# A change to a kernel

A Trainium2 kernel in raw Bass. Each change is traced through the code before it is run; then its result is given, and at the end why.

## The inputs

From the reference program:

~~~python
kernel_name = 'mk_adaln_d1_jaxref_r8_cbb38b'
_drawn_inputs = setup_inputs
def setup_inputs(seed: int=0):
    np.random.seed(seed)
    _w = jnp.asarray
    def _L0_attn_setup():
        import jax, jax.numpy as jnp
        import numpy as np
        import math
        D = 128
        H = 16
        HEAD_D = D // H
        T = 256
        B = 4
        key = jax.random.key(seed)
        k1, k2, k3 = jax.random.split(key, 3)
        x = jax.random.normal(k1, (B, T, D), dtype=jnp.float32)
        w_attn = jax.random.normal(k2, (D, D + 2 * HEAD_D), dtype=jnp.float32) * (1.0 / math.sqrt(D))
        w_proj = jax.random.normal(k3, (D, D), dtype=jnp.float32) * (1.0 / math.sqrt(D))
        return {'x': x, 'w_attn': w_attn, 'w_proj': w_proj}
    _L0_attn_in = _L0_attn_setup()
    def _L0_ffn_setup():
        import jax, jax.numpy as jnp
        import numpy as np
        B, S, D, H, E, K = (2, 128, 128, 64, 16, 4)
        HS = 2 * H
        def silu(z):
            return z * jax.nn.sigmoid(z)
        key = jax.random.key(seed)
        ks = jax.random.split(key, 8)
        sc = lambda fan_in: 1.0 / np.sqrt(fan_in)
        x = jax.random.normal(ks[0], (B, S, D), jnp.float32)
        gate_w = jax.random.normal(ks[1], (E, D), jnp.float32) * sc(D)
        ws_in = jax.random.normal(ks[2], (D, HS), jnp.float32) * sc(D)
        vs_in = jax.random.normal(ks[3], (D, HS), jnp.float32) * sc(D)
        ws_out = jax.random.normal(ks[4], (HS, D), jnp.float32) * sc(HS)
        e_win = jax.random.normal(ks[5], (E, D, H), jnp.float32) * sc(D)
        e_vin = jax.random.normal(ks[6], (E, D, H), jnp.float32) * sc(D)
        e_wout = jax.random.normal(ks[7], (E, H, D), jnp.float32) * sc(H)
        return {'x': x, 'gate_w': gate_w, 'ws_in': ws_in, 'vs_in': vs_in, 'ws_out': ws_out, 'e_win': e_win, 'e_vin': e_vin, 'e_wout': e_wout}
    _L0_ffn_in = _L0_ffn_setup()
    _L0_c = _w((lambda *s: np.random.randn(*s).astype(np.float32) * 0.05)(2, 128))
    _L0_wmod = _w((lambda *s: np.random.randn(*s).astype(np.float32) * 0.05)(128, 6 * 128) * 128 ** (-0.5))
    _d = {'L0_attn_x': _L0_attn_in['x'], 'L0_attn_w_attn': _L0_attn_in['w_attn'], 'L0_attn_w_proj': _L0_attn_in['w_proj'], 'L0_ffn_gate_w': _L0_ffn_in['gate_w'], 'L0_ffn_ws_in': _L0_ffn_in['ws_in'], 'L0_ffn_vs_in': _L0_ffn_in['vs_in'], 'L0_ffn_ws_out': _L0_ffn_in['ws_out'], 'L0_ffn_e_win': _L0_ffn_in['e_win'], 'L0_ffn_e_vin': _L0_ffn_in['e_vin'], 'L0_ffn_e_wout': _L0_ffn_in['e_wout'], 'L0_c': _L0_c, 'L0_wmod': _L0_wmod}
    _x0 = _d['L0_attn_x']
    _d['L0_attn_x'] = jax.random.normal(jax.random.fold_in(jax.random.key(seed), 1), (2, 1024, 128), dtype=_x0.dtype)
    del _x0
    return _d
def setup_inputs(seed=0):
    import zlib
    import numpy as np
    out = dict(_drawn_inputs(seed))
    spreads = {}
    factors = {}
    for name, (base, spread) in spreads.items():
        noise = np.random.default_rng([zlib.crc32(name.encode()), seed]).standard_normal(out[name].shape)
        drawn = base * np.exp(spread * noise) if base else spread * noise
        out[name] = jnp.asarray(drawn.astype(out[name].dtype))
    for name, factor in factors.items():
        out[name] = (out[name] * factor).astype(out[name].dtype)
    return out
~~~

## The kernel

This version passes the check below. Parts that the changes do not touch are left out, as marked.

~~~python
import concourse.bass as bass
from concourse import mybir
from contextlib import ExitStack
def adaln_attention_moe_kernel(nc, x_d, w_attn_d, w_proj_d, gate_d, ws_in_d, vs_in_d, ws_out_d,
                               e_win_d, e_vin_d, e_wout_d, c_d, wmod_d, out_d):
    f32, bf16, f32r = mybir.dt.float32, mybir.dt.bfloat16, mybir.dt.float32r
    ALU, ACT, AX = mybir.AluOpType, mybir.ActivationFunctionType, mybir.AxisListType
    B, T, D = x_d.shape
    P = 128
    HD = (w_attn_d.shape[1] - D) // 2
    H = D // HD
    E, _, F = e_win_d.shape
    TOPK = 4
    TB = T // P
    NU = B * TB
    CH = 4 * P
    NC = B * T // CH
    CB = T // CH
    G = 4
    HG = H // G
    GORDER = (0, 2, 1, 3)
    SCALE = float(HD) ** -0.5
    EPS = 1e-5
    LOW = -3.0e38
    NS, NM, NPB = 3, 3, 3
    FC = E * F // P
    EC = P // F
    Q = 64
    HH = H // 2
    NPAIR = HH // 2
    PRODUCTS = ((0, 2), (0, 1), (1, 1), (0, 0), (1, 0), (2, 0))
    KROWS = len(PRODUCTS) * HD
    MROWS, SROWS = 2 * KROWS, 2 * KROWS + 4
    LO_ROWS, MID_ROWS = HD, 3 * HD
    CHUNKS = [c for half in range(CB) for c in range(half, NC, CB)]
    LAST = CHUNKS[-1]
    order = [u for c in CHUNKS for u in (range(4 * c + 3, 4 * c - 1, -1) if c == LAST else range(4 * c, 4 * c + 4))]
    place = {u: p for p, u in enumerate(order)}
    turn_of = {c: i for i, c in enumerate(CHUNKS)}
    jobs = []
    for u in order:
# ... lines 42 to 54 left out
    STEP = 0.87
    MAX_LEAD, MAX_RATE = 9.0, 0.74
    SPACE = {"shift": 1.3, "oT": 1.7, "yT": 1.2, "proj": 1.4, "h2": 1.6, "route": 1.3, "combT": 1.3, "turn": 1.5,
             "hT": 1.6, "q0": 2.6, "q1": 2.6, "k": 2.6, "v": 1.2, "gated": 0.0}
    RANK = ("shift", "proj", "yT", "oT", "hT", "q0", "q1", "k", "v", "h2", "route", "combT", "turn", "down")
# ... lines 60 to 107 left out
    def emit(x):
        plan.append(x)
        then(x)
    def maxes():
        while vins and vins[0][0] <= st["now"]:
            emit(vins.pop(0)[1])
        while st["job"] < len(jobs) and st["spent"] <= st["now"] * MAX_RATE + MAX_LEAD:
            one_max()
    def one_max():
        j = st["job"]
        st["job"] += 1
        st["spent"] += 0.07 + 0.565 * jobs[j][5] * jobs[j][7] / CH
        plan.append(("max", j))
        if j == last_job[jobs[j][0]]:
            emit(("split_max", jobs[j][0]))
# ... lines 123 to 146 left out
    def step(cost):
        st["now"] += cost
        maxes()
        others()
    c0, c1 = CHUNKS[0], CHUNKS[1]
# ... lines 152 to 157 left out
    def through_shift(u):
        while st["job"] <= last_job[u]:
            one_max()
        while ("shift", u) not in plan:
            x = next(x for x in smalls if x[1] == ("shift", u))
            smalls.remove(x)
            emit(x[1])
# ... lines 165 to 206 left out
    at, use, uses = {}, {}, [0] * 4
# ... lines 208 to 218 left out
    q_no = {x[1]: n for n, x in enumerate(x for x in plan if x[0] == "q0")}
# ... lines 220 to 223 left out
    with ctx:
        def sb(name, shape, dt):
            return ctx.enter_context(nc.sbuf_tensor(name, shape, dt))
        def sem(name):
            return ctx.enter_context(nc.semaphore(name))
        xs = sb("xs", [P, NU, D], f32)
        xn = sb("xn", [P, 2, 4, D], f32)
        hT = sb("hT", [P, NC, CH], f32)
        w_attn = sb("w_attn", [P, D + 2 * HD], f32)
# ... lines 233 to 245 left out
        wk = sb("wk", [P, P], f32)
        rowno, colno = sb("rowno", [P, 1], f32), sb("colno", [P, Q, 2], f32)
        has_mid, has_lo, is_one = sb("has_mid", [P, 1], f32), sb("has_lo", [P, 1], f32), sb("is_one", [P, 1], f32)
        k_hi_part = sb("k_hi_part", [P, CH], bf16)
        k_rest = sb("k_rest", [P, CH], f32)
        k_mid_part = sb("k_mid_part", [P, CH], bf16)
# ... lines 252 to 258 left out
        mv = sb("mv", [P, NU, 2], f32)
        neg_half = sb("neg_half", [P, 4], f32)
        rstd = sb("rstd", [P, NU], f32)
        qp = [sb(f"qp{i}", [Q, 2, CH, 2], bf16) for i in range(3)]
        q_left = sb("q_left", [Q, CH, 2], f32)
        qa = sb("qa", [P, B, NPAIR, 2 * T], bf16)
        k_all = sb("k_all", [P, CH], bf16)
        ka = sb("ka", [P, 2, B, T], bf16)
        in_group = sb("in_group", [P, 4], f32)
        va = sb("va", [P, NU, 32], f32)
        mn = sb("mn", [P, 2, 2, 2, 2, NPAIR], f32)
        shift = sb("shift", [P, 2, 4, 2, NPAIR], bf16)
        shiftT = sb("shiftT", [32, 2, P], bf16)
        pr = sb("pr", [P, NPB, G, CH], f32)
        osb = sb("osb", [P, 2, CH], f32)
        rec = sb("rec", [P, 2, H], f32)
        y = sb("y", [P, 2, D], f32)
        yT = sb("yT", [P, 2, P], f32)
        ident = sb("ident", [P, P], f32)
        identb = sb("identb", [P, P], bf16)
        onehot = sb("onehot", [P, Q, 2], bf16)
        tri = sb("tri", [P, Q], bf16)
        SENT = E + TOPK
        eg = sb("eg", [P, NU, SENT], f32)
        rest = sb("rest", [P, 4, SENT], f32)
        top = sb("top", [P, 4, 8], f32)
        tsum = sb("tsum", [P, 2, 4], f32)
        fT = sb("fT", [P, CH], f32)
        res = sb("res", [P, 2, 4, D], f32)
        comb_d = nc.dram_tensor("comb_rows", [NC, E, CH], f32, kind="Internal").ap()
        bank = [ctx.enter_context(nc.psum_tensor(f"bank{i}", [P, CH], f32)) for i in range(8)]
        s_bank, m_bank, o_bank = bank[0:NS], bank[NS:NS + NM], bank[6]
        small = [bank[7], o_bank, bank[1], bank[2]]
        x_in = [sem(f"x_in{c}") for c in range(NC)]
        w_attn_in, w_proj_in, c_in, wmod_in, gate_in = (sem("w_attn_in"), sem("w_proj_in"), sem("c_in"), sem("wmod_in"),
                                                        sem("gate_in"))
        q_in = [sem(f"q_in{c}") for c in range(NC)]
        shift_in = [sem(f"shift_in{u}") for u in range(NU)]
        consts, wk_ready, rows_ready, cleared = sem("consts"), sem("wk_ready"), sem("rows_ready"), sem("cleared")
        tri_ready, picker_ready = sem("tri_ready"), sem("picker_ready")
        dve, pool = sem("dve"), sem("pool")
        stats_ready, rstd_ready, xn_ready = sem("stats_ready"), sem("rstd_ready"), sem("xn_ready")
        c_exp, csil_ready, gs_ready, projg_ready = sem("c_exp"), sem("csil_ready"), sem("gs_ready"), sem("projg_ready")
        small_ready = [sem(f"small_ready{i}") for i in range(4)]
        small_read = [sem(f"small_read{i}") for i in range(4)]
        q_hi, k_hi, q_parts, k_mid, k_left, k_done = (
            sem("q_hi"), sem("k_hi"), sem("q_parts"), sem("k_mid"), sem("k_left"),
            sem("k_done"))
        s_ready, s_read, m_ready, m_read = sem("s_ready"), sem("s_read"), sem("m_ready"), sem("m_read")
        max_split, masked = sem("max_split"), sem("masked")
        pv_done, evac_done = sem("pv_done"), sem("evac_done")
        x1_stats, share_ready, sent_ready = sem("x1_stats"), sem("share_ready"), sem("sent_ready")
        w_in, up_split, h2_parts = sem("w_in"), sem("up_split"), sem("h2_parts")
# ... lines 312 to 314 left out
        out_sent = [sem(f"out_sent{c}") for c in range(NC)]
        block = ctx.enter_context(nc.Block())
        @block.sync
        def _(sp):
            xv = x_d.rearrange("b (t p) d -> p (b t) d", p=P)
            sp.dma_start(xs[:, 4 * c0:4 * c0 + 4, :], xv[:, 4 * c0:4 * c0 + 4, :]).then_inc(x_in[c0], 16)
            sp.dma_start(w_attn[:, :], w_attn_d).then_inc(w_attn_in, 16)
            for c in CHUNKS[1:]:
                sp.dma_start(xs[:, 4 * c:4 * c + 4, :], xv[:, 4 * c:4 * c + 4, :]).then_inc(x_in[c], 16)
            sp.dma_start(gate_w[:, :], gate_d).then_inc(gate_in, 16)
            sp.dma_start(w_proj[:, :], w_proj_d).then_inc(w_proj_in, 16)
            for x in plan:
                kind = x[0]
                if kind == "q_rest" and x[2]:
                    c = x[1]
                    b, t0 = c // CB, c % CB * CH
                    sp.wait_ge(q_hi, 2 * q_no[c] + 2)
                    for i in range(3):
                        if i == 1:
                            sp.wait_ge(q_parts, q_no[c] + 1)
                        for n in range(len(PRODUCTS)):
                            if PRODUCTS[n][0] == i:
                                for hf in range(2):
                                    r = KROWS * hf + n * HD
                                    sp.dma_start(qa[r:r + HD, b, :, 2 * t0:2 * t0 + 2 * CH],
                                                 qp[i][32 * hf:32 * hf + 32, q_no[c] % 2, :, :]).then_inc(q_in[c], 16)
                elif kind == "fetch":
                    for i, w_d in enumerate((e_win_d, e_vin_d)):
                        sp.dma_start(sl[:, 2 * i:2 * i + 2, :].rearrange("p s (e f) -> p (s e) f", f=F),
                                     w_d.rearrange("e d f -> d e f")).then_inc(w_in, 16)
                    sp.dma_start(w_out[:, 1:, :], e_wout_d.rearrange("(c s) f d -> (s f) c d", s=EC)).then_inc(w_in, 16)
                    sp.dma_start(sl[:, 4, 0:P], ws_in_d).then_inc(w_in, 16)
                    sp.dma_start(sl[:, 4, P:2 * P], vs_in_d).then_inc(w_in, 16)
                    sp.dma_start(w_out[:, 0, :], ws_out_d).then_inc(w_in, 16)
                elif kind == "shift":
                    u = x[1]
                    b, t = u // TB, u % TB
                    sp.wait_ge(small_read[at[x]], use[x] + 1)
                    for hf in range(2):
                        for a in range(2):
                            r, s = MROWS + 2 * hf, 8 * (2 * hf + a)
                            q0 = 2 * (t * P + Q * a)
                            sp.dma_start(qa[r:r + 2, b, :, q0:q0 + 2 * Q],
                                         shiftT[s:s + 8, place[u] % 2, :]).then_inc(shift_in[u], 16)
                elif kind == "combT" and x[1] != LAST:
                    c = x[1]
                    sp.wait_ge(small_read[at[x]], use[x] + 1)
                    sp.dma_start(comb_d[c], combT[:, turn_of[c] % 2, :]).then_inc(comb_out[c], 16)
                elif kind == "spread":
                    c = x[1]
                    sp.wait_ge(comb_out[c], 16)
                    if turn_of[c]:
                        sp.wait_ge(gated_up, FC * turn_of[c])
                    rows = comb_d[c].rearrange("(f s) t -> s f t", s=EC)
                    for s in range(EC):
                        sp.dma_start(comb_wide[F * s:F * s + F, :, :],
                                     rows[s].unsqueeze(0).broadcast_to([F, FC, CH])).then_inc(comb_in[c], 16)
                elif kind == "turn":
                    c = x[1]
                    ov = out_d.rearrange("b (t p) d -> p (b t) d", p=P)
                    sp.wait_ge(small_read[at[x]], use[x] + 1)
                    sp.dma_start(ov[:, 4 * c:4 * c + 4, :], res[:, turn_of[c] % 2, :, :]).then_inc(out_sent[c], 16)
            for c in range(NC):
                sp.wait_ge(out_sent[c], 16)
        @block.gpsimd
        def _(gp):
            steps = [0]
            def own(ins):
                steps[0] += 1
                ins.then_inc(pool, 1)
                gp.wait_ge(pool, steps[0])
            def split(hi, lo, whole, done):
                own(gp.tensor_copy(hi, whole))
                gp.tensor_tensor(lo, whole, hi, ALU.subtract).then_inc(done, 1)
            gp.iota(rowno[:, :], pattern=[[0, 1]], base=0, channel_multiplier=1,
                    allow_small_or_imprecise_dtypes=True).then_inc(rows_ready, 1)
            gp.memset(wk[:, :], 0.0).then_inc(cleared, 1)
            gp.memset(neg_half[:, :], -0.5).then_inc(pool, 1)
            steps[0] += 1
            own(gp.memset(ident[:, :], 0.0))
            gp.affine_select(out=ident[:, :], in_=ident[:, :], compare_op=ALU.not_equal, fill=1.0, base=0,
                             pattern=[[-1, P]], channel_multiplier=1).then_inc(consts, 1)
            for x in plan:
                kind = x[0]
                if kind in ("norm", "norm2"):
# ... lines 400 to 403 left out
                    else:
                        gp.wait_ge(x1_stats, 4 * turn_of[c] + 4)
                    own(gp.tensor_scalar(rstd[:, us], mv[:, us, 1], EPS, None, ALU.add))
                    gp.tensor_tensor(rstd[:, us], rstd[:, us], neg_half[:, :], ALU.pow).then_inc(rstd_ready, 1)
                    k = norm_no[x]
                    if x not in (("norm", c0), ("norm2", LAST)):
# ... lines 410 to 413 left out
                        for i in range(4):
                            u = 4 * c + i
                            ins = gp.tensor_scalar(xn[:, k % 2, i, :], xs[:, u, :], mv[:, u, 0:1], rstd[:, u:u + 1],
                                                   ALU.subtract, ALU.mult)
                        ins.then_inc(xn_ready, 1)
                    if x == ("norm", c0):
                        gp.iota(colno[:, :, :], pattern=[[1, Q], [0, 2]], base=0, channel_multiplier=0,
                                allow_small_or_imprecise_dtypes=True).then_inc(rows_ready, 1)
                        own(gp.memset(va[:, :, :], 0.0))
                        gp.memset(va[:, :, HD:HD + 1], 1.0).then_inc(cleared, 1)
                        gp.wait_ge(consts, 1)
                        gp.tensor_copy(identb[:, :], ident[:, :]).then_inc(consts, 1)
                        own(gp.tensor_scalar(in_group[:, 2:3], rowno[:, :], float(MROWS), None, ALU.is_ge))
                        own(gp.tensor_scalar(in_group[:, 3:4], rowno[:, :], float(MROWS + 2), None, ALU.is_lt))
                        own(gp.tensor_tensor(in_group[:, 2:3], in_group[:, 2:3], in_group[:, 3:4], ALU.mult))
                        own(gp.tensor_scalar(in_group[:, 3:4], rowno[:, :], float(KROWS), None, ALU.is_lt))
                        own(gp.tensor_tensor(in_group[:, 0:1], in_group[:, 2:3], in_group[:, 3:4], ALU.add))
                        gp.tensor_scalar(in_group[:, 1:2], in_group[:, 0:1], -1.0, 1.0, ALU.mult, ALU.add
                                         ).then_inc(rows_ready, 1)
                elif kind == "cond":
                    gp.wait_ge(small_read[at[x]], use[x] + 1)
                    own(gp.tensor_scalar(mod[:, 4, :], mod[:, 4, :], 1.0, None, ALU.add))
                    own(gp.tensor_scalar(gs[:, 1, :], mod[:, 5, :], 0.0, 2.0, ALU.is_ge, ALU.mult))
                    own(gp.tensor_scalar(gs[:, 1, :], gs[:, 1, :], -1.0, None, ALU.add))
                    own(gp.tensor_tensor(gs[:, 0, :], mod[:, 5, :], gs[:, 1, :], ALU.mult))
                    own(gp.tensor_scalar(gs[:, 0, :], gs[:, 0, :], 0.25, None, ALU.max))
                    gp.tensor_tensor(gs[:, 0, :], gs[:, 0, :], gs[:, 1, :], ALU.mult).then_inc(gs_ready, 1)
                elif kind == "gates":
                    gp.wait_ge(small_read[at[x]], use[x] + 1)
                    own(gp.tensor_scalar(gw[:, 1, :, :], gw[:, 0, :, :], 0.0, 2.0, ALU.is_ge, ALU.mult))
                    own(gp.tensor_scalar(gw[:, 1, :, :], gw[:, 1, :, :], -1.0, None, ALU.add))
                    own(gp.tensor_tensor(gw[:, 0, :, :], gw[:, 0, :, :], gw[:, 1, :, :], ALU.mult))
# ... lines 446 to 448 left out
                    gp.tensor_tensor(w_projg[:, :, :], gw[:, 0, :, :], w_proj[:, :].unsqueeze(1).broadcast_to([P, B, D]),
                                     ALU.mult).then_inc(projg_ready, 1)
                elif kind == "q_rest" and x[1] != c0 and x[2]:
                    c = x[1]
                    k = q_no[c]
                    gp.wait_ge(small_read[at["q0", c]], use["q0", c] + 1)
                    gp.wait_ge(small_read[at["q1", c]], use["q1", c] + 1)
                    own(gp.tensor_copy(qp[1][:, k % 2, :, :], q_left[:, :, :]))
                    gp.tensor_tensor(qp[2][:, k % 2, :, :], q_left[:, :, :], qp[1][:, k % 2, :, :], ALU.subtract
                                     ).then_inc(q_parts, 1)
                elif kind == "k_mid" and x[1] != c0:
                    c = x[1]
                    gp.wait_ge(k_mid, q_no[c] + 1)
                    gp.wait_ge(k_done, q_no[c])
                    gp.tensor_tensor(k_all[:, :], k_rest[:, :], k_mid_part[:, :], ALU.subtract).then_inc(k_left, 1)
                elif kind == "picker":
                    gp.memset(eg[:, :, E:SENT], -1.0).then_inc(pool, 1)
                    steps[0] += 1
                    own(gp.memset(picker[:, :, :], 0.0))
                    for i in range(1, TOPK):
                        ins = gp.memset(eg[:, :, E + i:E + i + 1], -1.0 - i)
# ... lines 470 to 481 left out
                elif kind == "h2_split":
# ... lines 483 to 485 left out
                    if turn_of[c] >= 2:
                        gp.wait_ge(m_ready, in_m["vin", CHUNKS[turn_of[c] - 2], FC] + 1)
                    split(hT_parts[:, k, 0, :], hT_parts[:, k, 1, :], hT[:, c, :], h2_parts)
                elif kind == "gate":
                    c, f = x[1:]
                    gp.wait_ge(comb_in[c], 32)
                    gp.wait_ge(s_read, in_s["hin", c, f] + 1)
                    gp.tensor_tensor(sl[:, f, :], sl[:, f, :], comb_wide[:, f - 1, :], ALU.mult).then_inc(gated_up, 1)
                elif kind == "scores":
                    n, g = x[1:]
# ... lines 496 to 503 left out
        def _(act):
            act.dma_start(cT[:, :], c_d.rearrange("b d -> d b"), allow_slow_non_contiguous=True).then_inc(c_in, 16)
            act.dma_start(wmod[:, :, :], wmod_d.rearrange("k (j d) -> k j d", j=6)).then_inc(wmod_in, 16)
            for x in plan:
# ... lines 508 to 522 left out
                elif kind in ("q0", "q1"):
# ... lines 524 to 526 left out
                    if k >= 2:
                        act.wait_ge(q_in[CHUNKS[k - 2]], 12 * 16)
                    act.activation(qp[0][:, k % 2, :, int(kind[1])], small[at[x]][0:Q, :], ACT.Copy).then_inc(q_hi, 1)
                elif kind == "k":
                    c = x[1]
                    k = q_no[c]
                    act.wait_ge(small_ready[at[x]], use[x] + 1)
                    act.wait_ge(rows_ready, 4)
                    if k:
                        act.wait_ge(small_read[at["k", CHUNKS[k - 1]]], use["k", CHUNKS[k - 1]] + 1)
                    act.activation(k_hi_part[:, :], small[at[x]][:, :], ACT.Copy, scale=has_mid[:, :]).then_inc(k_hi, 1)
                elif kind == "k_mid":
                    c = x[1]
                    k = q_no[c]
                    act.wait_ge(small_read[at["k", c]], use["k", c] + 1)
                    if k:
                        act.wait_ge(k_left, k)
                    act.activation(k_mid_part[:, :], k_rest[:, :], ACT.Copy, scale=has_lo[:, :]).then_inc(k_mid, 1)
                elif kind == "shift":
                    u = x[1]
# ... lines 547 to 582 left out
                elif kind == "combT":
                    c = x[1]
                    act.wait_ge(small_ready[at[x]], use[x] + 1)
                    if turn_of[c] >= 2:
                        act.wait_ge(comb_out[CHUNKS[turn_of[c] - 2]], 16)
                    act.activation(combT[:, turn_of[c] % 2, :], small[at[x]][0:E, :], ACT.Copy).then_inc(small_read[at[x]], 1)
                elif kind == "gated":
                    c = x[1]
                    d = ("down", c)
                    act.wait_ge(small_ready[at[d]], use[d] + 1)
                    act.activation(fT[:, :], small[at[d]][:, :], ACT.Copy, scale=gs[:, 0, c // CB:c // CB + 1]
                                   ).then_inc(small_read[at[d]], 1)
        @block.vector
        def _(v):
            steps = [0]
            def own(ins):
                steps[0] += 1
                ins.then_inc(dve, 1)
                v.wait_ge(dve, steps[0])
            for x in plan:
                kind = x[0]
                if kind == "stats":
                    c = x[1]
                    v.wait_ge(x_in[c], 16)
                    for u in range(4 * c, 4 * c + 4):
                        steps[0] += 1
                        v.bn_stats(stat6[:, u, :], xs[:, u, :]).then_inc(dve, 1)
                    v.wait_ge(dve, steps[0])
                    for u in range(4 * c, 4 * c + 4):
# ... lines 612 to 624 left out
                elif kind == "silu":
# ... lines 626 to 628 left out
                    own(v.tensor_tensor(csil[:, 3, :], cT[:, :], csil[:, 2, :], ALU.mult))
                    v.tensor_copy(csil_wide[:, :, :], csil[:, 3, :].unsqueeze(2).broadcast_to([P, B, P])
                                  ).then_inc(csil_ready, 1)
                elif kind == "cond":
                    v.wait_ge(w_attn_in, 16)
                    for s in range(2):
                        for hf in range(2):
                            ins = v.tensor_copy(
                                wq[:, Q * s + 32 * hf:Q * s + 32 * hf + 32].rearrange("p (d r) -> p d r", r=NPAIR),
                                w_attn[:, 64 * hf:64 * hf + 64].rearrange("p (r s d) -> p s d r", s=2, d=HD)[:, s])
                    ins.then_inc(wk_ready, 1)
                    v.wait_ge(cleared, 1)
                    v.tensor_copy(wk[:, 0:MROWS].rearrange("p (x d) -> p x d", d=HD),
                                  w_attn[:, D:D + HD].unsqueeze(1).broadcast_to([P, MROWS // HD, HD])
                                  ).then_inc(wk_ready, 1)
                    v.wait_ge(small_ready[at[x]], use[x] + 1)
                    own(v.tensor_copy(mod[:, :, :], small[at[x]][:, 0:6 * B].rearrange("p (j b) -> p j b", b=B)))
                    v.tensor_scalar(mod[:, 1, :], mod[:, 1, :], 1.0, None, ALU.add).then_inc(small_read[at[x]], 1)
                    v.wait_ge(rows_ready, 2)
                    v.tensor_scalar(onehot[:, :, :], colno[:, :, :], rowno[:, 0:1], None, ALU.is_equal)
                    v.tensor_scalar(tri[:, :], colno[:, :, 0], rowno[:, 0:1], LOW, ALU.is_gt, ALU.mult).then_inc(tri_ready, 1)
                    v.wait_ge(rows_ready, 3)
                    v.wait_ge(tri_ready, 1)
                    own(v.tensor_scalar(has_mid[:, :], rowno[:, :], float(KROWS), -float(KROWS), ALU.is_ge, ALU.mult))
                    own(v.tensor_tensor(rowno[:, :], rowno[:, :], has_mid[:, :], ALU.add))
                    v.tensor_scalar(has_mid[:, :], rowno[:, :], float(MID_ROWS), None, ALU.is_lt)
                    v.tensor_scalar(has_lo[:, :], rowno[:, :], float(LO_ROWS), None, ALU.is_lt)
                    v.tensor_scalar(is_one[:, :], rowno[:, :], float(KROWS), None, ALU.is_ge).then_inc(rows_ready, 1)
                elif kind == "gates":
                    v.wait_ge(small_ready[at[x]], use[x] + 1)
                    v.tensor_copy(gateT[:, :], small[at[x]][:, B * D:B * D + E])
                    v.tensor_copy(gw[:, 0, :, :], small[at[x]][:, 0:B * D].rearrange("p (b d) -> p b d", b=B)
                                  ).then_inc(small_read[at[x]], 1)
                elif kind == "q_rest":
# ... lines 663 to 670 left out
                    if c == c0 and s:
                        v.wait_ge(small_read[at["q0", c]], use["q0", c] + 1)
                        v.wait_ge(small_read[at[q]], use[q] + 1)
                        own(v.tensor_copy(qp[1][:, k % 2, :, :], q_left[:, :, :]))
                        v.tensor_tensor(qp[2][:, k % 2, :, :], q_left[:, :, :], qp[1][:, k % 2, :, :], ALU.subtract
                                        ).then_inc(q_parts, 1)
                elif kind == "k_rest":
                    c = x[1]
                    k = q_no[c]
                    v.wait_ge(k_hi, k + 1)
                    if k:
                        v.wait_ge(k_left, k)
                    v.scalar_tensor_tensor(k_rest[:, :], small[at["k", c]][:, :], is_one[:, :], k_hi_part[:, :],
                                           ALU.add, ALU.subtract).then_inc(small_read[at["k", c]], 1)
                elif kind == "k_mid" and x[1] == c0:
                    v.wait_ge(k_mid, 1)
                    v.tensor_tensor(k_all[:, :], k_rest[:, :], k_mid_part[:, :], ALU.subtract).then_inc(k_left, 1)
                elif kind == "k_set":
                    c = x[1]
                    b, t0 = c // CB, c % CB * CH
                    v.wait_ge(k_left, q_no[c] + 1)
                    for hf in range(2):
                        ins = v.tensor_scalar(ka[:, hf, b, t0:t0 + CH], k_all[:, :], in_group[:, hf:hf + 1], None, ALU.mult)
                    ins.then_inc(k_done, 1)
                elif kind == "v":
                    c = x[1]
                    v.wait_ge(small_ready[at[x]], use[x] + 1)
                    v.wait_ge(cleared, 2)
                    v.tensor_copy(va[:, 4 * c:4 * c + 4, 0:HD], small[at[x]][:, 0:4 * HD].rearrange("p (t d) -> p t d", d=HD)
                                  ).then_inc(small_read[at[x]], 1)
                elif kind == "max":
                    u, a, part, hf, r, n, k0, w, m = jobs[x[1]]
                    k = in_m[x]
                    v.wait_ge(m_ready, k + 1)
                    if x[1] and jobs[x[1] - 1][0] != u and place[u] >= 2:
                        v.wait_ge(max_split, place[u] - 1)
                    v.tensor_reduce(mn[:, place[u] % 2, part, hf, a, r:r + n],
                                    m_bank[k % NM][:, 0:n * w].rearrange("p (n w) -> p n w", w=w), AX.X, ALU.max, negate=True
                                    ).then_inc(m_read, 1)
                elif kind == "split_max":
# ... lines 711 to 719 left out
                    own(v.tensor_copy(shift[:, s, :, 0, :], whole))
                    v.tensor_tensor(shift[:, s, :, 1, :], whole, shift[:, s, :, 0, :], ALU.subtract).then_inc(max_split, 1)
                elif kind == "oT":
                    u = x[1]
# ... lines 724 to 731 left out
                    v.tensor_tensor(y[:, p, :].rearrange("p (g h d) -> p h g d", h=HG, g=G), o[:, :, :, 0:HD],
                                    r.unsqueeze(3).broadcast_to([P, HG, G, HD]), ALU.mult).then_inc(small_read[at[x]], 1)
                elif kind == "proj":
                    u = x[1]
                    v.wait_ge(small_ready[at[x]], use[x] + 1)
                    v.tensor_tensor(xs[:, u, :], xs[:, u, :], small[at[x]][:, 0:D], ALU.add).then_inc(small_read[at[x]], 1)
                    v.wait_ge(small_read[at[x]], use[x] + 1)
                    own(v.bn_stats(stat6[:, u, :], xs[:, u, :]))
                    v.bn_aggr(mv[:, u, :], stat6[:, u, :]).then_inc(x1_stats, 1)
                elif kind == "pick":
# ... lines 742 to 760 left out
                    v.tensor_tensor(eg[:, us, 0:E], rest[:, :, 0:E], tsum[:, 1, :].unsqueeze(2).broadcast_to([P, 4, E]),
                                    ALU.mult).then_inc(share_ready, 1)
                elif kind == "comb":
                    c, f = x[1:]
                    k = in_m[x]
                    v.wait_ge(s_read, in_s["hin", c, f] + 1)
                    v.wait_ge(m_ready, k + 1)
                    v.tensor_tensor(sl[:, f, :], sl[:, f, :], m_bank[k % NM][:, :], ALU.mult).then_inc(m_read, 1)
                elif kind == "vin":
                    c, f = x[1:]
# ... lines 771 to 775 left out
                    else:
                        v.wait_ge(gated_up, gate_no["gate", c, f] + 1)
                    v.wait_ge(m_ready, k + 1)
                    v.tensor_tensor(sl[:, f, :], sl[:, f, :], m_bank[k % NM][:, :], ALU.mult).then_inc(m_read, 1)
                elif kind == "turn":
                    c = x[1]
                    p = turn_of[c]
                    v.wait_ge(small_ready[at[x]], use[x] + 1)
                    if p >= 2:
                        v.wait_ge(out_sent[CHUNKS[p - 2]], 16)
                    v.tensor_tensor(res[:, p % 2, :, :], small[at[x]][:, :].rearrange("p (t d) -> p t d", d=D),
                                    xs[:, 4 * c:4 * c + 4, :], ALU.add).then_inc(small_read[at[x]], 1)
        @block.tensor
        def _(pe):
            def mm(out, lhsT, rhs, start=True, stop=True):
                return pe.matmul(out, lhsT, rhs, start=start, stop=stop, skip_group_check=True)
            def small_free(x):
                if use[x]:
                    pe.wait_ge(small_read[at[x]], use[x])
            PARTS = ((0, 0), (1, 0), (0, 1))
            pe.wait_ge(consts, 1)
            for x in plan:
# ... lines 798 to 820 left out
                elif kind in ("q0", "q1"):
# ... lines 822 to 824 left out
                    pe.wait_ge(wk_ready, 1)
                    mm(small[at[x]][0:Q, :], wq[:, Q * s:Q * s + Q], hT[:, c, :]).then_inc(small_ready[at[x]], 1)
                elif kind == "k":
                    c = x[1]
                    pe.wait_ge(wk_ready, 2)
                    small_free(x)
                    mm(small[at[x]][:, :], wk[:, :], hT[:, c, :]).then_inc(small_ready[at[x]], 1)
                elif kind == "v":
                    c = x[1]
# ... lines 834 to 837 left out
                elif kind == "max":
# ... lines 839 to 841 left out
                    if x[1] == 0:
                        pe.wait_ge(tri_ready, 1)
                    if x[1] == 0 or jobs[x[1] - 1][0] // 4 != u // 4:
                        pe.wait_ge(q_in[u // 4], 12 * 16)
                        pe.wait_ge(k_done, q_no[u // 4] + 1)
                    if k >= NM:
                        pe.wait_ge(m_read, k - NM + 1)
                    to = m_bank[k % NM][:, 0:n * w].rearrange("p (n w) -> p n w", w=w)
                    q0 = t * P + Q * a
                    for i in range(n):
                        ins = mm(to[:, i, :], qa[0:MROWS, b, r + i, 2 * q0:2 * q0 + 2 * Q],
                                 ka[0:MROWS, hf, b, k0:k0 + w], stop=not m)
                    if m:
                        ins = mm(to[:, :, w - Q:w], onehot[:, :, :].rearrange("p q s -> p (q s)"),
                                 tri[:, :].unsqueeze(1).broadcast_to([P, n, Q]), start=False)
                    ins.then_inc(m_ready, 1)
                elif kind == "shift":
                    u = x[1]
                    pe.wait_ge(max_split, split_no[u] + 1)
                    pe.wait_ge(consts, 2)
                    small_free(x)
# ... lines 863 to 881 left out
                elif kind == "hin":
                    c, f = x[1:]
                    k = in_s[x]
                    pe.wait_ge(up_split, 3)
                    pe.wait_ge(h2_parts, turn_of[c] + 1)
                    pe.wait_ge(s_read, k - NS + 1)
                    for n, (i, j) in enumerate(PARTS):
# ... lines 889 to 899 left out
                elif kind == "comb":
# ... lines 901 to 904 left out
                    pe.wait_ge(m_read, k - NM + 1)
                    mm(m_bank[k % NM][:, :], picker[:, f - 1, :], combT[:, turn_of[c] % 2, :]).then_inc(m_ready, 1)
                elif kind == "down":
                    c, f = x[1:]
# ... lines 909 to 944 left out
                elif kind == "proj":
# ... lines 946 to 948 left out
                    small_free(x)
                    mm(small[at[x]][:, 0:D], yT[:, place[u] % 2, :], w_projg[:, u // TB, :]).then_inc(small_ready[at[x]], 1)
                elif kind == "route":
                    c = x[1]
# ... lines 953 to 958 left out
                elif kind == "combT":
                    c = x[1]
                    pe.wait_ge(share_ready, turn_of[c] + 1)
                    small_free(x)
                    for i in range(4):
# ... lines 964 to 972 left out
_INS = ["L0_attn_x", "L0_attn_w_attn", "L0_attn_w_proj", "L0_ffn_gate_w", "L0_ffn_ws_in", "L0_ffn_vs_in",
        "L0_ffn_ws_out", "L0_ffn_e_win", "L0_ffn_e_vin", "L0_ffn_e_wout", "L0_c", "L0_wmod"]
def kernel(**inputs):
# ... lines 976 to 981 left out
    for name in _INS:
        a = _np.ascontiguousarray(inputs[name])
        arrays[f"in_{name}"] = a
        args.append(nc.dram_tensor(f"in_{name}", a.shape, _mybir.dt.from_np(a.dtype), kind="ExternalInput").ap())
    x = inputs["L0_attn_x"]
    args.append(nc.dram_tensor("out_x", x.shape, _mybir.dt.float32, kind="ExternalOutput").ap())
# ... lines 988 to 991 left out
~~~

## The check

Each version is built for the chip and then run in the instruction-level simulator with its race detector on. The run must end, and the outputs must be finite and agree with the reference within bounds. A version can fail by a data race, a semaphore race, a deadlock, NaN or inf, wrong values, a read of memory that it has not written, or a refusal by the build. The simulator fills memory that was never written with NaN and refuses most reads of bytes that still belong to an earlier tile. The race detector takes semaphore waits and drains, with what follows from them, as order. Queue order serves between TensorE's matmuls and transposes, except in the row-tile case below; on another engine it does not order a compute instruction's write after an earlier compute instruction's read, whatever the distance. It also counts as data races, when nothing orders them, two engines on one PSUM bank and 32-partition quadrant, reads included; two matmuls from different row tiles of one tiling mode into one bank and quadrant; and two Pool instructions in which different Q7 cores both read or both write the same 16 partitions, the cores being counted from each operand's start partition. A wait on an engine's compute instruction covers its earlier compute instructions. Most reads of SBUF or PSUM bytes last written under another tensor's name are refused, padding included.

## Change 1, to the kernel above

~~~diff
--- before.py
+++ after.py
@@ -30,7 +30,7 @@
     NPAIR = HH // 2
     PRODUCTS = ((0, 2), (0, 1), (1, 1), (0, 0), (1, 0), (2, 0))
     KROWS = len(PRODUCTS) * HD
-    MROWS, SROWS = 2 * KROWS, 2 * KROWS + 4
+    SROWS = Q + KROWS + 2
     LO_ROWS, MID_ROWS = HD, 3 * HD
     CHUNKS = [c for half in range(CB) for c in range(half, NC, CB)]
     LAST = CHUNKS[-1]
@@ -262,7 +262,7 @@
         qp = [sb(f"qp{i}", [Q, 2, CH, 2], bf16) for i in range(3)]
         q_left = sb("q_left", [Q, CH, 2], f32)
         qa = sb("qa", [P, B, NPAIR, 2 * T], bf16)
-        k_all = sb("k_all", [P, CH], bf16)
+        k_all = sb("k_all", [P, B, T], bf16)
         ka = sb("ka", [P, 2, B, T], bf16)
         in_group = sb("in_group", [P, 4], f32)
         va = sb("va", [P, NU, 32], f32)
@@ -284,7 +284,6 @@
         top = sb("top", [P, 4, 8], f32)
         tsum = sb("tsum", [P, 2, 4], f32)
         fT = sb("fT", [P, CH], f32)
-        res = sb("res", [P, 2, 4, D], f32)
         comb_d = nc.dram_tensor("comb_rows", [NC, E, CH], f32, kind="Internal").ap()
         bank = [ctx.enter_context(nc.psum_tensor(f"bank{i}", [P, CH], f32)) for i in range(8)]
         s_bank, m_bank, o_bank = bank[0:NS], bank[NS:NS + NM], bank[6]
@@ -329,13 +328,14 @@
                     c = x[1]
                     b, t0 = c // CB, c % CB * CH
                     sp.wait_ge(q_hi, 2 * q_no[c] + 2)
+                    sp.wait_ge(cleared, 2)
                     for i in range(3):
                         if i == 1:
                             sp.wait_ge(q_parts, q_no[c] + 1)
                         for n in range(len(PRODUCTS)):
                             if PRODUCTS[n][0] == i:
                                 for hf in range(2):
-                                    r = KROWS * hf + n * HD
+                                    r = Q * hf + n * HD
                                     sp.dma_start(qa[r:r + HD, b, :, 2 * t0:2 * t0 + 2 * CH],
                                                  qp[i][32 * hf:32 * hf + 32, q_no[c] % 2, :, :]).then_inc(q_in[c], 16)
                 elif kind == "fetch":
@@ -352,7 +352,7 @@
                     sp.wait_ge(small_read[at[x]], use[x] + 1)
                     for hf in range(2):
                         for a in range(2):
-                            r, s = MROWS + 2 * hf, 8 * (2 * hf + a)
+                            r, s = Q * hf + KROWS, 8 * (2 * hf + a)
                             q0 = 2 * (t * P + Q * a)
                             sp.dma_start(qa[r:r + 2, b, :, q0:q0 + 2 * Q],
                                          shiftT[s:s + 8, place[u] % 2, :]).then_inc(shift_in[u], 16)
@@ -373,7 +373,7 @@
                     c = x[1]
                     ov = out_d.rearrange("b (t p) d -> p (b t) d", p=P)
                     sp.wait_ge(small_read[at[x]], use[x] + 1)
-                    sp.dma_start(ov[:, 4 * c:4 * c + 4, :], res[:, turn_of[c] % 2, :, :]).then_inc(out_sent[c], 16)
+                    sp.dma_start(ov[:, 4 * c:4 * c + 4, :], xs[:, 4 * c:4 * c + 4, :]).then_inc(out_sent[c], 16)
             for c in range(NC):
                 sp.wait_ge(out_sent[c], 16)
         @block.gpsimd
@@ -390,6 +390,7 @@
                     allow_small_or_imprecise_dtypes=True).then_inc(rows_ready, 1)
             gp.memset(wk[:, :], 0.0).then_inc(cleared, 1)
             gp.memset(neg_half[:, :], -0.5).then_inc(pool, 1)
+            gp.memset(qa[32:64, :, :, :], 0.0).then_inc(cleared, 1)
             steps[0] += 1
             own(gp.memset(ident[:, :], 0.0))
             gp.affine_select(out=ident[:, :], in_=ident[:, :], compare_op=ALU.not_equal, fill=1.0, base=0,
@@ -423,13 +424,8 @@
                         gp.memset(va[:, :, HD:HD + 1], 1.0).then_inc(cleared, 1)
                         gp.wait_ge(consts, 1)
                         gp.tensor_copy(identb[:, :], ident[:, :]).then_inc(consts, 1)
-                        own(gp.tensor_scalar(in_group[:, 2:3], rowno[:, :], float(MROWS), None, ALU.is_ge))
-                        own(gp.tensor_scalar(in_group[:, 3:4], rowno[:, :], float(MROWS + 2), None, ALU.is_lt))
-                        own(gp.tensor_tensor(in_group[:, 2:3], in_group[:, 2:3], in_group[:, 3:4], ALU.mult))
-                        own(gp.tensor_scalar(in_group[:, 3:4], rowno[:, :], float(KROWS), None, ALU.is_lt))
-                        own(gp.tensor_tensor(in_group[:, 0:1], in_group[:, 2:3], in_group[:, 3:4], ALU.add))
-                        gp.tensor_scalar(in_group[:, 1:2], in_group[:, 0:1], -1.0, 1.0, ALU.mult, ALU.add
-                                         ).then_inc(rows_ready, 1)
+                        gp.tensor_scalar(in_group[:, 0:1], rowno[:, :], float(KROWS + 2), None, ALU.is_lt)
+                        gp.tensor_scalar(in_group[:, 1:2], rowno[:, :], float(Q), None, ALU.is_ge).then_inc(rows_ready, 1)
                 elif kind == "cond":
                     gp.wait_ge(small_read[at[x]], use[x] + 1)
                     own(gp.tensor_scalar(mod[:, 4, :], mod[:, 4, :], 1.0, None, ALU.add))
@@ -459,8 +455,8 @@
                 elif kind == "k_mid" and x[1] != c0:
                     c = x[1]
                     gp.wait_ge(k_mid, q_no[c] + 1)
-                    gp.wait_ge(k_done, q_no[c])
-                    gp.tensor_tensor(k_all[:, :], k_rest[:, :], k_mid_part[:, :], ALU.subtract).then_inc(k_left, 1)
+                    b, t0 = c // CB, c % CB * CH
+                    gp.tensor_tensor(k_all[:, b, t0:t0 + CH], k_rest[:, :], k_mid_part[:, :], ALU.subtract).then_inc(k_left, 1)
                 elif kind == "picker":
                     gp.memset(eg[:, :, E:SENT], -1.0).then_inc(pool, 1)
                     steps[0] += 1
@@ -638,19 +634,17 @@
                                 w_attn[:, 64 * hf:64 * hf + 64].rearrange("p (r s d) -> p s d r", s=2, d=HD)[:, s])
                     ins.then_inc(wk_ready, 1)
                     v.wait_ge(cleared, 1)
-                    v.tensor_copy(wk[:, 0:MROWS].rearrange("p (x d) -> p x d", d=HD),
-                                  w_attn[:, D:D + HD].unsqueeze(1).broadcast_to([P, MROWS // HD, HD])
+                    v.tensor_copy(wk[:, :].rearrange("p (f x d) -> p f x d", f=2, d=HD)[:, :, 0:len(PRODUCTS), :],
+                                  w_attn[:, D:D + HD].unsqueeze(1).unsqueeze(1).broadcast_to([P, 2, len(PRODUCTS), HD])
                                   ).then_inc(wk_ready, 1)
                     v.wait_ge(small_ready[at[x]], use[x] + 1)
                     own(v.tensor_copy(mod[:, :, :], small[at[x]][:, 0:6 * B].rearrange("p (j b) -> p j b", b=B)))
                     v.tensor_scalar(mod[:, 1, :], mod[:, 1, :], 1.0, None, ALU.add).then_inc(small_read[at[x]], 1)
-                    v.wait_ge(rows_ready, 2)
+                    v.wait_ge(rows_ready, 3)
+                    own(v.tensor_scalar(has_mid[:, :], rowno[:, :], float(Q), -float(Q), ALU.is_ge, ALU.mult))
+                    own(v.tensor_tensor(rowno[:, :], rowno[:, :], has_mid[:, :], ALU.add))
                     v.tensor_scalar(onehot[:, :, :], colno[:, :, :], rowno[:, 0:1], None, ALU.is_equal)
                     v.tensor_scalar(tri[:, :], colno[:, :, 0], rowno[:, 0:1], LOW, ALU.is_gt, ALU.mult).then_inc(tri_ready, 1)
-                    v.wait_ge(rows_ready, 3)
-                    v.wait_ge(tri_ready, 1)
-                    own(v.tensor_scalar(has_mid[:, :], rowno[:, :], float(KROWS), -float(KROWS), ALU.is_ge, ALU.mult))
-                    own(v.tensor_tensor(rowno[:, :], rowno[:, :], has_mid[:, :], ALU.add))
                     v.tensor_scalar(has_mid[:, :], rowno[:, :], float(MID_ROWS), None, ALU.is_lt)
                     v.tensor_scalar(has_lo[:, :], rowno[:, :], float(LO_ROWS), None, ALU.is_lt)
                     v.tensor_scalar(is_one[:, :], rowno[:, :], float(KROWS), None, ALU.is_ge).then_inc(rows_ready, 1)
@@ -684,18 +678,19 @@
                                            ALU.add, ALU.subtract).then_inc(small_read[at["k", c]], 1)
                 elif kind == "k_mid" and x[1] == c0:
                     v.wait_ge(k_mid, 1)
-                    v.tensor_tensor(k_all[:, :], k_rest[:, :], k_mid_part[:, :], ALU.subtract).then_inc(k_left, 1)
+                    b, t0 = c0 // CB, c0 % CB * CH
+                    v.tensor_tensor(k_all[:, b, t0:t0 + CH], k_rest[:, :], k_mid_part[:, :], ALU.subtract).then_inc(k_left, 1)
                 elif kind == "k_set":
                     c = x[1]
                     b, t0 = c // CB, c % CB * CH
                     v.wait_ge(k_left, q_no[c] + 1)
                     for hf in range(2):
-                        ins = v.tensor_scalar(ka[:, hf, b, t0:t0 + CH], k_all[:, :], in_group[:, hf:hf + 1], None, ALU.mult)
+                        ins = v.tensor_scalar(ka[:, hf, b, t0:t0 + CH], k_all[:, b, t0:t0 + CH], in_group[:, hf:hf + 1], None, ALU.mult)
                     ins.then_inc(k_done, 1)
                 elif kind == "v":
                     c = x[1]
                     v.wait_ge(small_ready[at[x]], use[x] + 1)
-                    v.wait_ge(cleared, 2)
+                    v.wait_ge(cleared, 3)
                     v.tensor_copy(va[:, 4 * c:4 * c + 4, 0:HD], small[at[x]][:, 0:4 * HD].rearrange("p (t d) -> p t d", d=HD)
                                   ).then_inc(small_read[at[x]], 1)
                 elif kind == "max":
@@ -779,11 +774,8 @@
                     v.tensor_tensor(sl[:, f, :], sl[:, f, :], m_bank[k % NM][:, :], ALU.mult).then_inc(m_read, 1)
                 elif kind == "turn":
                     c = x[1]
-                    p = turn_of[c]
                     v.wait_ge(small_ready[at[x]], use[x] + 1)
-                    if p >= 2:
-                        v.wait_ge(out_sent[CHUNKS[p - 2]], 16)
-                    v.tensor_tensor(res[:, p % 2, :, :], small[at[x]][:, :].rearrange("p (t d) -> p t d", d=D),
+                    v.tensor_tensor(xs[:, 4 * c:4 * c + 4, :], small[at[x]][:, :].rearrange("p (t d) -> p t d", d=D),
                                     xs[:, 4 * c:4 * c + 4, :], ALU.add).then_inc(small_read[at[x]], 1)
         @block.tensor
         def _(pe):
@@ -849,11 +841,11 @@
                     to = m_bank[k % NM][:, 0:n * w].rearrange("p (n w) -> p n w", w=w)
                     q0 = t * P + Q * a
                     for i in range(n):
-                        ins = mm(to[:, i, :], qa[0:MROWS, b, r + i, 2 * q0:2 * q0 + 2 * Q],
-                                 ka[0:MROWS, hf, b, k0:k0 + w], stop=not m)
+                        ins = mm(to[:, i, :], qa[Q * hf:Q * hf + KROWS, b, r + i, 2 * q0:2 * q0 + 2 * Q],
+                                 k_all[Q * hf:Q * hf + KROWS, b, k0:k0 + w], stop=not m)
                     if m:
-                        ins = mm(to[:, :, w - Q:w], onehot[:, :, :].rearrange("p q s -> p (q s)"),
-                                 tri[:, :].unsqueeze(1).broadcast_to([P, n, Q]), start=False)
+                        ins = mm(to[:, :, w - Q:w], onehot[Q * hf:Q * hf + Q, :, :].rearrange("p q s -> p (q s)"),
+                                 tri[Q * hf:Q * hf + Q, :].unsqueeze(1).broadcast_to([Q, n, Q]), start=False)
                     ins.then_inc(m_ready, 1)
                 elif kind == "shift":
                     u = x[1]
~~~

### Trace

1. Hunks in order.
- `MROWS` goes; `SROWS` = 64+48+2 = 114 (was 100).
- `k_all` becomes [128, 2, 1024] bf16; `res` is removed.
- SP "q_rest": new `sp.wait_ge(cleared, 2)`; q rows land at `64*hf + 8n`, rows 0..47 and 64..111.
- SP "shift": rows 48..49 and 112..113.
- SP "turn": stores from `xs`.
- Pool preamble: `gp.memset(qa[32:64, ...], 0.0)` increments `cleared`.
- Pool `in_group`: two instructions, no `own`.
- Pool and Vector "k_mid": write `k_all[:, b, t0:t0+CH]`; Pool's `k_done` wait goes.
- Vector "cond": `wk` filled at columns 0..47 and 64..111; `rowno` folded modulo 64 before `onehot` and `tri`; the `tri_ready` wait goes.
- "k_set" reads the slice; "v" waits `cleared >= 3`.
- Vector "turn": writes `xs` in place; the `out_sent` wait goes.
- PE "max": operands start at partition `64*hf`, 48 rows; the mask matmul uses 64 rows from `64*hf`.

2. `cleared`. Increments are all on Pool: `wk` 1, `qa` 2, `va` 3. Waits: 1 (`wk` copy), 2 (SP before the `qa` DMAs), 3 ("v"). Each names the right instruction. Does the `qa` memset clash with its neighbours? It only writes, 32 partitions from 32; the neighbours write `neg_half` and `ident`, different tensors. The operand starts at partition 32 and is counted from there, so core 0 writes partitions 32..47, which cores 2 writes in the neighbours. The check counts two Pool instructions in which different cores write "the same 16 partitions"; if that is taken regardless of tensor, the memset clashes with `memset(wk)`, `memset(neg_half)` and `memset(ident)`, none of which is separated from it by a wait. The Trainium skill, "GPSIMD Engine Reference", states that consecutive Pool instructions are no barrier between cores. A data race is possible here; whether differing bytes count is not settled by the printed text.

3. `qa` coverage. Rows 0..113 are read by the scores matmul (left out, through `SROWS`). Rows 0..47 and 64..111 come from q DMAs, 48..49 and 112..113 from shift DMAs, 50..63 from the memset. Shift DMAs over rows 48..49 follow SP's `cleared >= 2` wait, since a shift follows its chunk's "q_rest" in the plan. Source `qp[i][32hf:32hf+32]` against destination 8 rows × 4 pairs is unchanged in shape; 12 DMAs per chunk still give 12*16.

4. Removed `v.wait_ge(tri_ready, 1)`. It ordered the `rowno` overwrite after the reads by `onehot` and `tri`; those reads now follow the overwrite, behind `own`. `rows_ready` counts: iota `rowno` 1, iota `colno` 2, `in_group` 3, `is_one` 4. The wait for 3 covers both Pool reads of `rowno`, as a wait on a compute instruction covers earlier compute instructions of that engine. `has_mid` is read by the `own` add, then rewritten later: the `own` wait orders it. `own` on `rowno` orders the new read by `onehot`. Clean.

5. Values. `rowno` is p mod 64. `has_mid` = row < 24, `has_lo` = row < 8, `is_one` = row ≥ 48, in both halves. `wk` view: 128 = 2 × 8 × 8, slots 0..5 filled, matching 6 products; columns 48..63 and 112..127 stay zero, so `k_all` there is 1. `in_group[:,0]` keeps rows 0..49, `in_group[:,1]` rows ≥ 64, so `ka[:, 0]` holds k and two ones at 48..49, `ka[:, 1]` holds k at 64..111 and ones at 112..113 within the 114 rows. Rows 50..63 give 0 × 0. Old `onehot` and `tri`: rows ≥ 64 of `onehot` were zero, so only 64 rows counted; now each half holds the same 64-row pattern. The arithmetic agrees.

6. `k_all` and the dropped `k_done` wait. Each chunk (b, t0) owns its slice: chunks 0, 2, 1, 3 give (0,0), (1,0), (0,512), (1,512), each written once, so no write follows a read. PE reads it after `k_done >= q_no+1`, which follows `k_left >= q_no+1`; earlier chunks' slices are covered by the lower counts. Chunk c0 is written by Vector, the later ones by Pool; ScalarE's `wait_ge(k_left, k)` before "k_mid" orders the increments. `k_rest` and `k_mid_part` reuse stays guarded by `k_left`.

7. "turn" in place. Earlier accesses to `xs[4c:4c+4]`: Vector "proj" write and `bn_stats` (behind `own`), Pool "norm2" reads signalled by `xn_ready`. The chain norm2 → h2 → hin → down → turn's `small_ready` passes through PE waits, partly left out. The DMA waits on `small_read`, incremented by the write. Each chunk's rows are written once, so the dropped `out_sent` wait guarded nothing that remains. Space: `k_all` grows 3 KiB, `res` frees 4 KiB.

8. PE "max" and row tiles. With hf = 0 the matmuls use 48 rows from partition 0; with hf = 1, 48 rows from partition 64. These are now different row tiles, writing all 128 output partitions (lhsT free size 2Q = 128). Within one job `hf` is fixed, and the mask matmul starts at the same partition with 64 rows, so one job stays in one row tile. Across jobs the bank is `m_bank[k % 3]`; reuse by job k is behind `pe.wait_ge(m_read, k - 3 + 1)`, which follows Vector's reduce of job k−3, which followed `m_ready`. So a bank passing from tile 0 to tile 64 is ordered by semaphore. Adjacent jobs use different banks. The Trainium skill, "PSUM — Partial Sum Buffer", forbids only different row tiles in one bank at once; this closes.

9. Accumulation flags. `mm(..., stop=not m)` with `start=True` for each i into one bank, then the mask with `start=False` over all n slices. Each start clears the bank's bits on all four quadrants, so for n > 1 the mask would overwrite earlier slices; n for masked jobs is set in left-out lines, and the change alters neither n nor the flags nor the quadrants written. Start partitions 0 and 64 are legal tile positions, and lhsT and rhs share them.

10. Is the 48-row matmul followed by the 64-row mask matmul one tiling mode? Both fit a 64-row tile at the same start; the same tile gets queue order. Are `s_bank` or small banks touched by tiled matmuls? No matmul there starts at partition 64: only those into `m_bank` do. Later "vin" and "comb" users of `m_bank` wait on `m_read` likewise.

11. The two `in_group` instructions both read `rowno` and write disjoint columns, all from partition 0, so each core keeps its own partitions. `rowno` was written by the iota; several `own` waits on Pool lie between.

12. Weighing. Values, counts, coverage and row tiles close. The open item is step 2: the `qa[32:64]` memset is the only printed Pool write not starting at partition 0, and under the check's counting core 0 writes partitions 32..47 while core 2 writes them in `memset(neg_half)` just before and `memset(ident)` just after, with no wait on either side. The rule as worded names partitions, not bytes. This is met in the first Pool instructions on every schedule. The forecast is a data race.

Verdict before the run: it fails with a data race (chance of passing: 38 in 100).

### Result

The version failed with a data race.

~~~text
RaceCondition: Serialization hazard (Pool instruction with Q7 core 2 writing SBUF partitions 32-47 then Pool instruction with Q7 core 0 writing SBUF partitions 32-47): the earlier instruction is Pool instruction #8 and engine Pool is only synchronized with Pool instructions through #4 when the current instruction issues; two Q7 cores both reading, or both writing, the same 16 SBUF partitions at the same time can corrupt data and hang the Pool engine (seen on trn2 hardware). Make the Pool engine wait for the earlier instruction's completion before it issues the current one.
Earlier instruction:
I-238 :  PL Memset out=[dt.float32@neg_half_set:[[4, 128], [1, 4]]] mode=Const constant=3204448256  update:S[pool]++1
Current instruction:
I-239 :  PL Memset out=[dt.bfloat16@qa_set+524288:[[16384, 32], [1, 16384]]] mode=Const constant=0  update:S[cleared]++1
~~~

## Trying a fix

Step 2 found this fault: I-238 is `memset(neg_half)`, Pool instruction #8, core 2 on partitions 32-47; I-239 is the `qa` memset, core 0; Pool is synchronized only through #4. Starting the memset at partition 0 matches the cores without waits, against `ident` as well.

~~~diff
--- before.py
+++ after.py
@@ -391,5 +391,5 @@
             gp.memset(wk[:, :], 0.0).then_inc(cleared, 1)
             gp.memset(neg_half[:, :], -0.5).then_inc(pool, 1)
-            gp.memset(qa[32:64, :, :, :], 0.0).then_inc(cleared, 1)
+            gp.memset(qa[0:64, :, :, :], 0.0).then_inc(cleared, 1)
             steps[0] += 1
             own(gp.memset(ident[:, :], 0.0))
~~~

From partition 0, cores 0 to 3 write partitions 0..63, the same sixteen each as in the neighbouring memsets. The extra rows 0..31 are overwritten by q DMAs, which already wait for `cleared >= 2`, so the new writes are ordered too. Counts and space do not change. The remaining risk is a second fault in left-out users of the new 64-row layout or of `xs`, which the early stop hid. A pass is likely. Chance of passing: 82 in 100.

The patched version passed the check.

The run confirms the repair in the simulator, with the race detector on; the patched version was not run on a chip. It cures the fault: each core now keeps its own partitions, and no wait is added. It gives up no part of the change; it only clears rows 0..31 as well, which the q DMAs overwrite. No second fault showed, so the forecast's worry about left-out users did not come true in the simulator.

## Why change 1 failed

The deciding rule comes from the check: Q7 cores are counted from each operand's start partition, and two cores writing the same 16 partitions without order is a hazard, whatever the tensor. Before the change the preamble memsets all started at partition 0, so each core kept its own partitions without waits. By the message such a hazard can corrupt data and hang the engine on trn2 hardware, so a run on a chip could go wrong too (not run).

The trace in hindsight. The forecast was right, and by the true cause. Step 2 found the pair of cores, and step 12 chose to read the rule by partitions rather than bytes. The message settles step 2's doubt: different tensors do count. Steps 3, 7 and 9 rested on left-out lines, and step 10 assumed a common 64-row tile; the patched version keeps those lines and passes, which clears them in the simulator alone. Step 7 is incomplete in several places, without harm: its list leaves out the reads of `xs` by "stats" and "norm", the printed guard skips Pool's reads of `xs` for `("norm2", LAST)`, and "written once" holds only for the write of "turn", since the input DMA and "proj" write the same rows earlier.

To carry over. When a change adds a Pool compute instruction, or moves an operand of one, so that its operand starts at a different partition than those of nearby Pool instructions, count the Q7 cores from each start partition. Where different cores both read or both write the same 16 partitions, order the two instructions with a wait or an explicit drain, or place the operands so that the same core serves those partitions; different tensors do not remove the hazard.
